# A change to a kernel

A Trainium2 kernel in raw Bass. Each change is traced through the code before it is run; then its result is given, and at the end why.

## The inputs

From the reference program:

~~~python
kernel_name = 'mk_metaformer_d1_conv_nchw512_r4_4e329b'
~~~

The reference program's inputs, by name, type and shape:

~~~text
x: float32 [4, 128, 32, 32]
L0_conv_w_scale1: float32 [32, 128, 1, 1]
L0_conv_gn1_g: float32 [32]
L0_conv_gn1_b: float32 [32]
L0_conv_w_cata: float32 [9, 32, 3, 3]
L0_conv_w_catb: float32 [9, 32, 3, 3]
L0_conv_w_catc: float32 [9, 32, 3, 3]
L0_conv_w_catd: float32 [9, 32, 3, 3]
L0_conv_w_scale2: float32 [32, 160, 1, 1]
L0_conv_gn2_g: float32 [32]
L0_conv_gn2_b: float32 [32]
L0_conv_w_scale3: float32 [128, 32, 1, 1]
L0_conv_gn3_g: float32 [128]
L0_conv_gn3_b: float32 [128]
L0_ffn_gate_w: float32 [8, 128]
L0_ffn_w1: float32 [8, 512, 128]
L0_ffn_b1: float32 [8, 512]
L0_ffn_w2: float32 [8, 128, 512]
L0_ffn_b2: float32 [8, 128]
~~~

## The kernel

This version passes the check below. Parts that the changes do not touch are left out, as marked.

~~~python
from contextlib import ExitStack
import concourse.bass as bass
import numpy as np
from concourse import mybir
from concourse.alu_op_type import AluOpType as ALU
ACT = mybir.ActivationFunctionType
F32 = mybir.dt.float32
F16 = mybir.dt.float16
I32 = mybir.dt.int32
U32 = mybir.dt.uint32
AX_X = mybir.AxisListType.X
P = 128
B, C, HH, WW = 4, 128, 32, 32
HW = HH * WW
T = B * HW
CI = 32
KK = 9
# ... lines 18 to 20 left out
WP = HH + 2 * PAD
HALF = HW // 2
RH = HH // 2
PT = HW // P
# ... lines 25 to 33 stand in the diff
SF = 2.0 ** 12
COLS = {}
def _cols():
# ... lines 37 to 51 stand in the diff
    base = COLS["ident"][0]
    def put(name, value, rows=P):
        a, b = COLS[name]
        c32[:rows, a - base:b - base] = value
    put("ident", np.eye(P))
    put("avg", 1.0 / C)
    put("group", np.kron(np.eye(C // 4), np.full((4, 4), 0.25)))
    fold = np.zeros((2, P // 2, B * KK))
    for pair in range(2):
        for w in range(2):
# ... lines 62 to 80 stand in the diff
    with ctx:
        def sb(name, shape, dt=F32):
            return ctx.enter_context(nc.sbuf_tensor(name, shape, dt))
        def sem(name):
            return ctx.enter_context(nc.semaphore(name))
        X = sb("X", [P, T])
# ... lines 87 to 93 stand in the diff
        WCB = sb("WCB", [P, KK, ND, P // 2], F16)
        W2B = sb("W2B", [P, 5, P])
        W3Z = sb("W3Z", [P, B, P])
        MV = sb("MV", [P, 4, HW])
        MSQ, VAR, LOG = MV[:, 0, :], MV[:, 1, :], MV[:, 2:4, :]
        Z = sb("Z", [P, HW])
        RX = sb("RX", [P, 2 * WP * WP])
        XD = RX[:, 0:WP * WP].rearrange("p (h w) -> p h w", w=WP)
        XP = [RX[:, (2 + i) * WP * WP // 2:(3 + i) * WP * WP // 2].bitcast(F16).rearrange("p (h w) -> p h w", w=WP)
# ... lines 103 to 105 left out
        XTL = RX[:, 0:TT * (C + E)].rearrange("p (t n) -> p t n", t=TT)
        st = sb("st", [P, 2, 6])
        aff = sb("aff", [P, 16])
        FE = sb("FE", [P, 2, PT * B * KK])
# ... lines 110 to 116 stand in the diff
        NROW = C
        XN = SCR[:, TT * C:TT * C + TT * NROW].rearrange("p (t n) -> p t n", n=NROW)
        XSQ = PR[:, 0:T // HW, :].rearrange("p a n -> p (a n)")
        Y2 = Z
        Y3_BANK = (0, 2, 6, 0)
        TOKEN_BANK = (5, 2, 3)
        OHN = 16
        OHR = SCR[:, 0:TT * C].bitcast(F16).rearrange("p (m r n) -> p m r n", r=P, n=OHN)
        OHQ = PR[:, :, :].rearrange("p a n -> p (a n)")[:, 0:3 * TT * NQ].bitcast(F16).rearrange(
            "p (m v q n) -> p m v q n", v=3, q=NQ, n=OHN)
        WIDE = RX[:, TT * (C + E):2 * WP * WP].bitcast(F16)
        IOTA_R = WIDE[:, 0:P * OHN].rearrange("p (r n) -> p r n", n=OHN)
        YIN = SCR[:, 0:2 * TT * C].rearrange("p (j t c) -> p j t c", j=2, c=C)
        CMB = PR[:, 0:2, :].rearrange("p s (i n) -> p s i n", n=C)
        OUT = PR[:, 2:4, :]
        st3 = sb("st3", [P, B, 2, 6])
        mv3 = sb("mv3", [P, 10, B])
        st4 = sb("st4", [P, TT, 6])
        ts = sb("ts", [P, 4, TT])
        gw = sb("gw", [P, 9, TT])
# ... lines 137 to 160 stand in the diff
        def prm_(name):
            a, b = COLS[name]
            return prm[:, a:b]
        def k16_(name):
            a, b = C16[name]
            return k16[:, a:b]
        def bank(i, n=512):
            return PS[:, i, 0:n]
        def banks2(i):
            return PS[:, i:i + 2, :].rearrange("p a n -> p (a n)")
# ... lines 171 to 194 left out
        oh_done, ohp_done, wide_done, gscale_done = sem("oh_done"), sem("ohp_done"), sem("wide_done"), sem("gscale_done")
# ... lines 196 to 201 left out
        tstat_done, tvar_done, tstd_done, taff_done = sem("tstat_done"), sem("tvar_done"), sem("tstd_done"), sem("taff_done")
        xn_done, rows_out = sem("xn_done"), [sem(f"rows_out{b}") for b in range(B)]
        gsub_done, gexp_done = sem("gsub_done"), sem("gexp_done")
        mask_done, rank_done = sem("mask_done"), sem("rank_done")
# ... lines 206 to 218 stand in the diff
        dve_step, pool_step = sem("dve_step"), sem("pool_step")
        out_done = [sem(f"out_done{b}") for b in range(B)]
        pool_held = sem("pool_held")
        PLAN = ('SsDssEsss', 'SsDssEsss', 'SsDssEsss', 'SPsPsDsPE')
# ... lines 223 to 241 left out
                if kind == "P":
                    ACCUMULATE.append((2 * n + 3 + h, d, n, h))
                if n % KK == KK - 1:
                    ACCUMULATE.append((2 * n + h + (14 if d < ND - 1 else 4), d, "S", h))
# ... lines 246 to 260 stand in the diff
            sp.dma_start(prm[:, :], small).then_inc(small_in, 16)
            for b in (1, 3):
                sp.dma_start(X[:, b * HW:(b + 1) * HW], x[b]).then_inc(x_in[b], 16)
            sp.dma_start(WALL[:, 0:E // 2, :], experts[:, 0:E // 2, :]).then_inc(w_in[0], 16)
            for b in range(B):
                sp.wait_ge(xn_done, PT * (b + 1))
                sp.dma_start(xr[b * HW:(b + 1) * HW, :].rearrange("(i p) n -> p i n", p=P),
                             XN[:, b * PT:(b + 1) * PT, :]).then_inc(rows_out[b], 16)
# ... lines 269 to 279 stand in the diff
                    sp.dma_start(out[b][:, h * HALF:(h + 1) * HALF],
                                 OUT[:, b % 2, h * HALF:(h + 1) * HALF]).then_inc(out_done[b], 16)
            for b in range(B):
                sp.wait_ge(out_done[b], 32)
        @block.gpsimd
        def _(pool):
# ... lines 286 to 288 left out
            for d in range(ND):
                for n in range(d * KK, (d + 1) * KK):
                    if PLAN[d][n % KK] == "s":
# ... lines 292 to 294 left out
                        nc.gpsimd.tensor_tensor(SUM2[:, d % 2, :], SUM2[:, d % 2, :], product_buffer(n),
                                                ALU.add).then_inc(ring_used, 1)
            steps = [0]
            def chain(ins):
                steps[0] += 1
                ins.then_inc(pool_step, 1)
                pool.wait_ge(pool_step, steps[0])
            def token_variance(b):
# ... lines 303 to 310 left out
                nc.gpsimd.tensor_scalar(ts[:, 1, s], ts[:, 1, s], 1.0 / C, LN_T_EPS, ALU.mult,
                                        ALU.add).then_inc(tvar_done, 1)
# ... lines 313 to 315 left out
                nc.gpsimd.tensor_tensor(nb[:, s], ts[:, 2, s], rN[:, s], ALU.mult).then_inc(taff_done, 1)
            pool.wait_ge(logit_done, ND)
            nc.gpsimd.tensor_copy(IOTA_R, k16_("iota").unsqueeze(2).to_broadcast([P, P, OHN])).then_inc(wide_done, 1)
            s = slice(HW, 2 * HW)
            pool.wait_ge(r3_done, 2)
            nc.gpsimd.tensor_tensor(X[:, s], X[:, s], R3[:, 1, :], ALU.add).then_inc(x1_done[1], 1)
# ... lines 322 to 324 left out
            nc.gpsimd.tensor_tensor(gw[:, 2, :], gw[:, 2, :], rN, ALU.mult).then_inc(gscale_done, 1)
            pool.wait_ge(gexp_done, 1)
            nc.gpsimd.tensor_scalar(gw[:, 4, :], gw[:, 3, :], 1.0, None, ALU.add).then_inc(gscale_done, 1)
            pool.wait_ge(gates_done, 1)
            nc.gpsimd.tensor_tensor(gates[:, 1, :], gw[:, 3, :], gates[:, 0, :], ALU.mult).then_inc(gates_done, 1)
            for b in range(B):
                pool.wait_ge(rows_out[b], 16)
            def gather(q):
                if q >= NR and q % 2 == 0:
                    pool.wait_ge(xt_done, (q - NR) // 2 + 1)
                    pool.sem_inc(pool_held, 1)
                nc.gpsimd.indirect_dma_start(GX[:, q % NR, :], None, xr, bass.IndirectOffsetOnAxis(
                    ap=dsti[:, 1, q:q + 1].bitcast(U32), axis=0)).then_inc(g_in[q % NR], 16)
            def scatter(q):
                if q % 2 == 0:
# ... lines 340 to 357 stand in the diff
            def inverse_std(out_, var, done):
                steps[0] += 1
                nc.scalar.activation(out_, var, ACT.Ln).then_inc(ln_done, 1)
                act.wait_ge(ln_done, steps[0])
                nc.scalar.activation(out_, out_, ACT.Exp, scale=-0.5).then_inc(done, 1)
            nc.scalar.preload_act_table_set("natural_log_exp_and_others")
            for b in (0, 2):
                act.dma_start(X[:, b * HW:(b + 1) * HW], x[b]).then_inc(x_in[b], 16)
            act.dma_start(k16[:, :], c16).then_inc(c16_in, 16)
            act.dma_start(WALL[:, E // 2:E, :], experts[:, E // 2:E, :]).then_inc(w_in[1], 16)
            for b in range(B):
                act.wait_ge(x_in[b], 16)
                nc.scalar.activation(XSQ[:, b * HW:(b + 1) * HW], X[:, b * HW:(b + 1) * HW],
                                     ACT.Square).then_inc(xsq_done, 1)
            for h in range(2):
                act.wait_ge(mean_done, h + 1)
                nc.scalar.activation(MSQ[:, h * HALF:(h + 1) * HALF], bank(h), ACT.Square).then_inc(mean2_done, 1)
# ... lines 375 to 382 left out
            nc.scalar.activation(XD[(slice(None),) + inner], plane(Z[:, :]), ACT.Relu,
                                 bias=aff[:, 5:6], scale=aff[:, 4:5]).then_inc(xd_done, 1)
            r = HI[1]
            nc.scalar.activation(XP[1][(r,) + inner], plane(Z[r, :]), ACT.Relu,
                                 bias=aff[r, 7:8], scale=aff[r, 6:7]).then_inc(xh_done, 1)
            def evacuate_logits(d):
# ... lines 389 to 391 left out
                for h in range(2):
                    nc.scalar.activation(LOG[:, d % 2, h * HALF:(h + 1) * HALF], PS[:, h, :],
                                         ACT.Copy, scale=1.0 / (SX * SW)).then_inc(log_done, 1)
            def exponential(d):
# ... lines 396 to 398 left out
                nc.scalar.activation(FHL[:, d, :, 0], FE[:, d % 2, :], ACT.Copy).then_inc(fhi_done, 1)
            def evacuate_filters(d):
                act.wait_ge(ft_done, d + 1)
                nc.scalar.activation(FT[0:8 * KK, d, :], PS[0:8 * KK, 5, :].bitcast(F16), ACT.Copy).then_inc(ftc_done, 1)
# ... lines 403 to 409 left out
            nc.scalar.activation(Y2[:, :], banks2(6), ACT.Relu, bias=aff[:, 5:6], scale=aff[:, 4:5]).then_inc(y2_done, 1)
            def relu3(images):
                part = slice(images[0], images[-1] + 1)
# ... lines 413 to 415 left out
                for b in images:
                    nc.scalar.activation(R3[:, b, :], banks2(Y3_BANK[b]), ACT.Relu,
                                         bias=mv3[:, 8, b:b + 1], scale=mv3[:, 7, b:b + 1]).then_inc(r3_done, 1)
            def evacuate_tokens(b, groups=range(PT // 2)):
                for g in (b * PT // 2 + i for i in groups):
                    act.wait_ge(tok_done, g + 1)
                    nc.scalar.activation(XTL[:, 2 * g:2 * g + 2, :].rearrange("p a n -> p (a n)"),
                                         PS[:, TOKEN_BANK[g % 3], 0:2 * (C + E)], ACT.Copy).then_inc(tokc_done, 1)
# ... lines 424 to 426 left out
            def token_norm(b, tiles=range(PT)):
                act.wait_ge(taff_done, b + 1)
                for t in (b * PT + i for i in tiles):
                    nc.scalar.activation(XN[:, t, 0:C], XTL[:, t, 0:C], ACT.Identity, bias=nb[:, t:t + 1],
                                         scale=rN[:, t:t + 1]).then_inc(xn_done, 1)
# ... lines 432 to 437 left out
            for i in range(PT // 2):
# ... lines 439 to 444 left out
            nc.scalar.activation(gw[:, 3, :], gw[:, 2, :], ACT.Exp).then_inc(gexp_done, 1)
            act.wait_ge(gscale_done, 2)
            nc.scalar.activation(gw[:, 4, :], gw[:, 4, :], ACT.Ln).then_inc(gexp_done, 1)
            act.wait_ge(gexp_done, 2)
# ... lines 449 to 477 stand in the diff
                        t = b * PT + h * PT // 2 + i
                        last = nc.scalar.activation(GY[:, (n % 2) * PT // 2 + i, :], YIN[:, 0, t, :], ACT.Copy,
                                                    scale=gates[:, 0, t:t + 1])
                    last.then_inc(gated_done, 1)
        @block.vector
        def _(dve):
            steps = [0]
            def chain(ins):
# ... lines 486 to 491 stand in the diff
            dve.wait_ge(wmean_done, 1)
            nc.vector.tensor_tensor(WC1[:, :], prm_("w1"), bank(7, CI), ALU.subtract).then_inc(wc_ready, 1)
            nc.vector.tensor_tensor(RG[:, P:P + E], prm_("gate"), PS[:, 7, CI:CI + E], ALU.subtract).then_inc(wc_ready, 1)
            chain(nc.vector.tensor_scalar(WCS[:, 0, :], prm_("wcat"), SW, None, ALU.mult))
            chain(nc.vector.scalar_tensor_tensor(WCS[:, 1, :], prm_("wcat"), SW, WCS[:, 0, :], ALU.mult, ALU.subtract))
            dve.wait_ge(zero_done, 6)
            for b in range(B):
# ... lines 499 to 503 left out
                w2 = prm_("w2").rearrange("p (s o) -> p s o", s=5)
                nc.vector.tensor_copy(W2B[rows, 0, b * CI:(b + 1) * CI], w2[rows, 0, :]).then_inc(w2b_ready, 1)
                nc.vector.tensor_scalar(W2B[rows, 1:5, b * CI:(b + 1) * CI], w2[rows, 1:5, :], 1.0 / SF, None,
                                        ALU.mult).then_inc(w2b_ready, 1)
                nc.vector.tensor_copy(W3Z[rows, b, :], prm_("w3")[rows, :]).then_inc(w3z_ready, 1)
            for h in range(2):
# ... lines 510 to 512 left out
                nc.vector.scalar_tensor_tensor(VAR[:, s], bank(4 + h), LN_C_EPS, MSQ[:, s], ALU.add,
                                               ALU.subtract).then_inc(var_done, 1)
# ... lines 515 to 522 left out
            nc.vector.tensor_scalar(aff[:, 1:2], aff[:, 1:2], GN_EPS, None, ALU.add).then_inc(gvar_done, 1)
# ... lines 524 to 527 left out
            nc.vector.tensor_scalar(aff[:, 6:8], aff[:, 4:6], SX, None, ALU.mult).then_inc(gaff_done, 1)
# ... lines 529 to 531 left out
            for i in range(2):
# ... lines 533 to 535 left out
                nc.vector.scalar_tensor_tensor(XP[i][(LO[i],) + inner], XD[r], SX, XP[i][r], ALU.mult,
                                               ALU.subtract).then_inc(xl_done, 1)
            def softmax(d, step):
# ... lines 539 to 541 left out
                if step == 0:
                    dve.wait_ge(tlog_done, d + 1)
                    nc.vector.tensor_reduce(m, tl, AX_X, ALU.max).then_inc(fmax_done, 1)
                if step == 1:
                    dve.wait_ge(fmax_done, d + 1)
                    nc.vector.tensor_tensor(fe, tl, wide, ALU.subtract).then_inc(fsub_done, 1)
                if step == 2:
                    dve.wait_ge(fexp_done, d + 1)
                    nc.vector.tensor_reduce(m, fe, AX_X, ALU.add).then_inc(fsum_done, 1)
# ... lines 551 to 553 left out
                if step == 4:
                    dve.wait_ge(frec_done, d + 1)
                    nc.vector.scalar_tensor_tensor(fe, fe, SF, wide, ALU.mult, ALU.mult).then_inc(fn_done, 1)
                if step == 5:
                    dve.wait_ge(fhi_done, d + 1)
                    nc.vector.tensor_tensor(FHL[:, d, :, 1], FE[:, d % 2, :], FHL[:, d, :, 0], ALU.subtract).then_inc(fhl_done, 1)
            for step in range(6):
                softmax(0, step)
            for n in range(NPR):
# ... lines 563 to 573 left out
                for h in range(2):
# ... lines 575 to 577 left out
                    nc.vector.tensor_tensor(plane(buffer[:, h * HALF:(h + 1) * HALF]),
                                            tap_view(XD, DILS[d], k, h * RH, RH),
                                            plane(bank(FB_BANK[(2 * n + h) % 3])), ALU.mult).then_inc(prod_done, 1)
                if kind == "E":
                    dve.wait_ge(prod_done, 2 * n + 2)
                    nc.vector.tensor_tensor(SUM1[:, d % 2, :], SUM1[:, d % 2, :], OWN, ALU.add).then_inc(own_used, 1)
# ... lines 584 to 587 left out
            nc.vector.tensor_scalar(aff[:, 1:2], aff[:, 1:2], GN_EPS, None, ALU.add).then_inc(gn2v_done, 1)
# ... lines 589 to 591 left out
            nc.vector.tensor_tensor(aff[:, 5:6], gn[:, 3:4], aff[:, 5:6], ALU.subtract).then_inc(gn2a_done, 1)
            def channel_stats(b):
                dve.wait_ge(y3_done, b + 1)
                for h in range(2):
                    last = nc.vector.bn_stats(st3[:, b, h, :], bank(Y3_BANK[b] + h))
                chain(last)
                chain(nc.vector.bn_aggr(mv3[:, 0:2, b], st3[:, b, :, :].rearrange("p a b -> p (a b)")))
            def channel_squares(a, b):
                m = mv3[:, :, a:b]
                chain(nc.vector.tensor_tensor(m[:, 2, :], m[:, 0, :], m[:, 0, :], ALU.mult))
                nc.vector.tensor_tensor(m[:, 1, :], m[:, 1, :], m[:, 2, :], ALU.add).then_inc(gs_done, b - a)
            def group_norm3(a, b):
# ... lines 604 to 607 left out
                nc.vector.scalar_tensor_tensor(m[:, 4, :], m[:, 3, :], GN_EPS, m[:, 4, :], ALU.add,
                                               ALU.subtract).then_inc(gn3v_done, b - a)
# ... lines 610 to 612 left out
                nc.vector.tensor_scalar(m[:, 8, :], m[:, 8, :], -1.0, gn[:, 5:6], ALU.mult,
                                        ALU.add).then_inc(gn3a_done, b - a)
            def residual(b):
                s = slice(b * HW, (b + 1) * HW)
                dve.wait_ge(r3_done, b + 1)
                nc.vector.tensor_tensor(X[:, s], X[:, s], R3[:, b, :], ALU.add).then_inc(x1_done[b], 1)
            def token_stats(b):
                for i in range(PT):
                    if i % 2 == 0:
                        dve.wait_ge(tokc_done, (b * PT + i) // 2 + 1)
                    last = nc.vector.bn_stats(st4[:, b * PT + i, :], XTL[:, b * PT + i, 0:C])
                last.then_inc(tstat_done, 1)
# ... lines 625 to 640 left out
            zeros, sl = g8[:, 5, :], g8[:, 0, :]
            before = flat8[:, 6 * E * TT:7 * E * TT + 1]
            def choose(a, b):
# ... lines 644 to 647 left out
                def largest(L, top, first, onehot):
# ... lines 649 to 651 left out
                    chain(nc.vector.tensor_reduce(first[:, a:b], code[:, a:b, :], AX_X, ALU.min))
                    chain(nc.vector.tensor_tensor(onehot[:, a:b, :], code[:, a:b, :], wide(first), ALU.is_equal))
                dve.wait_ge(tokc_done, b // 2)
                raw = XTL[:, a:b, C:C + E]
                largest(raw, gw[:, 1, :], gw[:, 6, :], oh1)
                chain(nc.vector.scalar_tensor_tensor(L[:, a:b, :], oh1[:, a:b, :], -1e30, raw, ALU.mult, ALU.add))
# ... lines 658 to 660 left out
            choose(0, 2 * PT)
            token_stats(2)
            choose(2 * PT, TT)
            et = "p (e t) -> p t e"
            nc.vector.tensor_tensor(mask16[:, :].rearrange(et, e=E), oh1, oh2, ALU.add).then_inc(mask_done, 1)
            nc.vector.tensor_tensor(gw[:, 2, :], gw[:, 5, :], gw[:, 1, :], ALU.subtract).then_inc(gsub_done, 1)
            token_stats(3)
            dve.wait_ge(rank_done, 1)
            dve.wait_ge(zeros_done, 2)
# ... lines 670 to 684 stand in the diff
            chain(nc.vector.tensor_copy(si[:, 0, :], slot[:, :]))
            chain(nc.vector.tensor_scalar(si[:, 1, :], si[:, 0, :], 7, None, ALU.arith_shift_right))
            nc.vector.tensor_scalar(si[:, 2, :], si[:, 0, :], P - 1, None, ALU.bitwise_and).then_inc(si_done, 1)
            nc.vector.tensor_copy(q16[:, :], si[:, 1, :]).then_inc(qr_done, 1)
# ... lines 689 to 692 left out
            for m in range(2 * TT // OHN):
                s = slice(m * OHN, (m + 1) * OHN)
                def over(v, k):
                    return v.unsqueeze(1).to_broadcast([P, k, OHN])
                nc.vector.tensor_tensor(OHQ[:, m, 2, :, :], IOTA_R[:, 0:NQ, :], over(q16[:, s], NQ),
                                        ALU.is_equal).then_inc(oh_done, 1)
                nc.vector.tensor_tensor(OHR[:, m, :, :], IOTA_R, over(r16[:, s], P), ALU.is_equal).then_inc(ohr_done, 1)
# ... lines 700 to 751 stand in the diff
                            last = nc.vector.scalar_tensor_tensor(CMB[:, b % 2, h * PT // 2 + i, :], YIN[:, 1, t, :],
                                                                  gates[:, 1, t:t + 1], GY[:, h * PT // 2 + i, :],
                                                                  ALU.mult, ALU.add)
                        last.then_inc(comb_done, 1)
                if b >= 1:
# ... lines 757 to 759 left out
                    for h in range(2):
                        dve.wait_ge(ot_done, 2 * c + h + 1)
                        nc.vector.tensor_tensor(OUT[:, c % 2, h * HALF:(h + 1) * HALF], bank(2 * (c % 2) + h),
                                                X[:, c * HW + h * HALF:c * HW + (h + 1) * HALF], ALU.add).then_inc(fin_done, 1)
        @block.tensor
        def _(pe):
            pe.wait_ge(small_in, 16)
            nc.tensor.matmul(bank(7, CI + E), prm_("avg"), prm[:, COLS["w1"][0]:COLS["gate"][1]],
                             start=True, stop=True).then_inc(wmean_done, 1)
            def per_image(first_bank, lhs, rhs, done, wait=None):
                for h in range(2):
                    for b in range(B):
                        if wait:
                            wait(b)
                        last = nc.tensor.matmul(PS[b * CI:(b + 1) * CI, first_bank + h, :], lhs,
                                                rhs[:, b * HW + h * HALF:b * HW + (h + 1) * HALF], start=True, stop=True)
                    last.then_inc(done, 1)
            per_image(0, prm_("avg")[:, 0:CI], X, mean_done, lambda b: pe.wait_ge(x_in[b], 16))
            per_image(4, prm_("avg")[:, 0:CI], XSQ, msq_done, lambda b: pe.wait_ge(xsq_done, b + 1))
# ... lines 779 to 782 left out
                    nc.tensor.matmul(bank(b), k16_("ident"), k16_("sel")[:, 0:HALF], start=True, stop=True)
            def logits(d, tap):
                if tap == 0 and d >= 1:
                    pe.wait_ge(log_done, 2 * d)
                for h in range(2):
                    for i, t in enumerate(XP):
                        if d == 0 and tap == 0 and h == 0:
                            pe.wait_ge(xl_done, i + 1)
                        last = nc.tensor.matmul(PS[i * (P // 2):(i + 1) * (P // 2), h, :], WCB[:, tap, d, :],
                                                tap_view(t, DILS[d], tap, h * RH, RH), start=(tap == 0), stop=(tap == KK - 1))
                if tap == KK - 1:
                    last.then_inc(logit_done, 1)
            def turn_logits(d, i):
# ... lines 796 to 799 left out
                last = nc.tensor.matmul(PS[:, 5, i * B * KK:(i + 1) * B * KK], LOG[:, d % 2, i * P:(i + 1) * P],
                                        prm_("fold"), start=True, stop=True)
                if i == PT - 1:
                    last.then_inc(tlog_done, 1)
            def turn_filters(d):
                pe.wait_ge(fhl_done, d + 1)
                w = 2 * B * KK
                for i in range(PT):
                    last = nc.tensor.transpose(PS[0:w, 5, i * (P // 2):(i + 1) * (P // 2)].bitcast(F16),
                                               FHL[:, d, :, :].rearrange("p a b -> p (a b)")[:, i * w:(i + 1) * w],
                                               k16_("ident"))
                last.then_inc(ft_done, 1)
            def spread(g):
# ... lines 813 to 818 left out
                nc.tensor.matmul(bank(FB_BANK[g % 3]), k16_("sel")[0:8 * KK, k * P:(k + 1) * P],
                                 FT[0:8 * KK, d, h * HALF:(h + 1) * HALF], start=True, stop=True).then_inc(fb_done, 1)
# ... lines 821 to 839 left out
            for h in range(2):
                last = nc.tensor.matmul(bank(6 + h), W2B[:, 0, :], tap_view(XD, 1, KK // 2, h * RH, RH),
                                        start=True, stop=False)
            last.then_inc(acc_done, 1)
# ... lines 844 to 849 left out
            for g in range(ACCUMULATE[-1][0] + 1):
# ... lines 851 to 855 left out
                d, at = divmod(g, 2 * KK)
# ... lines 857 to 864 left out
            def third_conv(b):
# ... lines 866 to 871 left out
                for h in range(2):
                    last = nc.tensor.matmul(bank(Y3_BANK[b] + h), W3Z[:, b, :], Y2[:, h * HALF:(h + 1) * HALF],
                                            start=True, stop=True)
                last.then_inc(y3_done, 1)
# ... lines 876 to 879 left out
            def tokens(b):
                pe.wait_ge(x1_done[b], 1)
                for g in range(b * PT // 2, (b + 1) * PT // 2):
# ... lines 883 to 886 left out
                    for i in range(2):
                        t = 2 * g + i
                        last = nc.tensor.matmul(PS[:, TOKEN_BANK[g % 3], i * (C + E):(i + 1) * (C + E)],
                                                X[:, t * P:(t + 1) * P], RG[:, :], start=True, stop=True)
                    last.then_inc(tok_done, 1)
# ... lines 892 to 902 left out
            nc.tensor.matmul(bank(0, E * TT), k16_("before"), mask16[:, :], start=True, stop=True)
            nc.tensor.matmul(bank(1, E * TT), k16_("ones"), mask16[:, :], start=True, stop=True).then_inc(rank_done, 1)
            for n in range(2 * TT):
                m = n // OHN
                if n % OHN == 0:
                    for ready in (ohp_done, ohr_done, ohq_done):
                        pe.wait_ge(ready, m + 1)
                last = nc.tensor.matmul(bank(4, 2 * NQ), OHR[:, m, :, n % OHN], OHQ[:, m, 0:2, :, n % OHN],
# ... lines 911 to 948 stand in the diff
                for h in range(2):
                    pe.wait_ge(comb_done, 2 * b + h + 1)
                    for i in range(PT // 2):
                        last = nc.tensor.transpose(PS[:, 2 * (b % 2) + h, i * P:(i + 1) * P],
                                                   CMB[:, b % 2, h * PT // 2 + i, :], prm_("ident"))
                    last.then_inc(ot_done, 1)
def kernel(**inputs):
    import concourse.bacc as _bacc
    from concourse.bass_utils import run_bass_kernel_spmd as _run
    a = {k.replace("L0_", ""): np.asarray(v) for k, v in inputs.items()}
    rep = lambda v: np.tile(v, (B, 1))
    col = lambda v, n: np.tile(v.reshape(-1, 1), (n, 1))
    wcat = np.stack([a[f"conv_w_cat{s}"].reshape(KK, CI, KK).transpose(1, 2, 0) for s in "abcd"], 2)
    c32, c16 = shape_constants()
    small = np.concatenate([
        col(a["conv_gn1_g"], B), col(a["conv_gn1_b"], B), col(a["conv_gn2_g"], B), col(a["conv_gn2_b"], B),
        col(a["conv_gn3_g"], 1), col(a["conv_gn3_b"], 1),
        a["conv_w_scale1"].reshape(CI, C).T, a["ffn_gate_w"].T,
        rep(wcat.reshape(CI, -1)),
        rep(a["conv_w_scale2"].reshape(CI, 5, CI).transpose(2, 1, 0).reshape(CI, -1)),
        rep(a["conv_w_scale3"].reshape(C, CI).T),
        c32], 1)
    arrays = {
        "x": a["x"].reshape(B, C, HW), "small": small, "c16": c16,
        "experts": np.concatenate([
# ... lines 974 to 980 stand in the diff
    aps = {k: nc.dram_tensor(k, v.shape, mybir.dt.from_np(v.dtype), kind="ExternalInput").ap() for k, v in arrays.items()}
    out = nc.dram_tensor("out", [B, C, HW], F32, kind="ExternalOutput").ap()
    build(nc, out=out, **aps)
    r = _run(nc, [arrays], core_ids=[0])
    return r.results[0]["out"].reshape(B, C, HH, WW)
~~~

## The check

Each version is built for the chip and then run in the instruction-level simulator with its race detector on. The run must end, and the outputs must be finite and agree with the reference within bounds. A version can fail by a data race, a semaphore race, a deadlock, NaN or inf, wrong values, a read of memory that it has not written, or a refusal by the build. The simulator fills memory that was never written with NaN and refuses most reads of bytes that still belong to an earlier tile.

## Change 1, to the kernel above

~~~diff
--- before.py
+++ after.py
@@ -25,9 +25,9 @@
 TT = T // P
 E, HID = 8, 512
 HC = HID // P
-PAIR = 2 * P
-NJ = (2 * T + E * (PAIR - 1)) // PAIR
-NQ = 2 * NJ
+NQ = 2 * TT
+STEP = 2 * P
+NJ = (2 * T + E * (STEP - 1)) // STEP
 LN_C_EPS, GN_EPS, LN_T_EPS = 1e-6, 1e-5, 1e-5
 SX = 2.0 ** 7
 SW = 2.0 ** 8
@@ -37,15 +37,15 @@
     at = 0
     for name, n in (("gn", 6), ("w1", CI), ("gate", E), ("wcat", KK * ND * KK), ("w2", 5 * CI),
                     ("w3", C), ("ident", P), ("avg", P), ("group", P), ("fold", 4 * KK), ("iota8", E),
-                    ("iotaq", NQ), ("row1", 1)):
+                    ("count", NJ), ("row", 1)):
         COLS[name] = (at, at + n)
         at += n
     return at
 NS = _cols()
-WX = {"w1": (0, HID), "w2": (HID, 2 * HID), "b1": (2 * HID, 2 * HID + HC), "b2": (2 * HID + HC, 2 * HID + HC + C)}
+WX = {"w1": (0, HID), "w2": (HID, 2 * HID), "b1": (2 * HID, 2 * HID + HC), "b2": (2 * HID + HC, 2 * HID + HC + 1)}
 NWX = WX["b2"][1]
 C16 = {"ident": (0, P), "before": (P, 2 * P), "ones": (2 * P, 3 * P), "iota": (3 * P, 4 * P),
-       "iotaq": (4 * P, 4 * P + NQ), "sel": (4 * P + NQ, 4 * P + NQ + KK * P)}
+       "sel": (4 * P, 4 * P + KK * P)}
 NC16 = C16["sel"][1]
 def shape_constants():
     c32 = np.zeros((P, NS - COLS["ident"][0]), np.float32)
@@ -62,19 +62,18 @@
             fold[pair, 2 * KK * w:2 * KK * (w + 1), 2 * KK * pair:2 * KK * (pair + 1)] = np.eye(2 * KK)
     put("fold", fold.reshape(P, B * KK))
     put("iota8", np.arange(E))
-    put("iotaq", np.arange(NQ))
-    put("row1", np.arange(1, P + 1)[:, None])
+    put("count", np.arange(1, NJ + 1))
+    put("row", np.arange(P)[:, None])
     c16 = np.zeros((P, NC16), np.float16)
     c16[:, 0:P] = np.eye(P)
     c16[:, P:2 * P] = np.triu(np.ones((P, P)), 1)
     c16[:, 2 * P:3 * P] = 1.0
     c16[:, 3 * P:4 * P] = np.arange(P)
-    c16[:, 4 * P:4 * P + NQ] = np.arange(NQ)
     sel = np.zeros((B, KK, 2, KK, B, CI), np.float16)
     for b in range(B):
         for k in range(KK):
             sel[b, k, :, k, b, :] = 1.0
-    c16[:B * KK * 2, 4 * P + NQ:] = sel.reshape(B * KK * 2, KK * P)
+    c16[:B * KK * 2, 4 * P:] = sel.reshape(B * KK * 2, KK * P)
     return c32, c16
 def build(nc, x, small, c16, experts, out):
     ctx = ExitStack()
@@ -87,7 +86,7 @@
         prm = sb("prm", [P, NS])
         k16 = sb("k16", [P, NC16], F16)
         WALL = sb("WALL", [P, E, NWX])
-        SCR = sb("SCR", [P, 2 * TT * C + NWX])
+        SCR = sb("SCR", [P, 2 * TT * C + STEP])
         RG = sb("RG", [P, P + E])
         WC1 = sb("WC1", [P, CI])
         WCS = sb("WCS", [P, 2, KK * ND * KK], F16)
@@ -110,7 +109,8 @@
         mx = sb("mx", [P, ND, PT * B])
         FHL = sb("FHL", [P, ND, PT * B * KK, 2], F16)
         FT = sb("FT", [P, ND, HW], F16)
-        PR = sb("PR", [P, 8, HW])
+        PRF = sb("PRF", [P, 8 * HW + STEP])
+        PR = PRF[:, 0:8 * HW].rearrange("p (a n) -> p a n", a=8)
         DIRECT = MV[:, 0:2, :]
         SUM1, SUM2, RING, OWN = PR[:, 0:2, :], PR[:, 2:4, :], PR[:, 4:7, :], PR[:, 7, :]
         R3 = PR[:, 0:4, :]
@@ -137,24 +137,26 @@
         rN, nb = gw[:, 0, :], ts[:, 3, :]
         g8 = FT[:, :, :].rearrange("p d n -> p (d n)").bitcast(F32).rearrange("p (k n) -> p k n", k=8)
         mask16 = sb("mask16", [P, E * TT], F16)
-        e8 = sb("e8", [P, 3, E])
+        e8 = sb("e8", [P, 4, E])
         e8i = sb("e8i", [P, 2, E], I32)
         si = sb("si", [P, 3, 2 * TT], I32)
         slot = sb("slot", [P, 2 * TT])
         q16, r16 = sb("q16", [P, 2 * TT], F16), sb("r16", [P, 2 * TT], F16)
-        ge = FHL[:, :, :, :].rearrange("p d g v -> p (d g v)").bitcast(F32)[:, 0:NQ * E]
-        eid = sb("eid", [P, NQ])
-        eidi = sb("eidi", [P, NQ], I32)
-        dst = sb("dst", [P, 2, NQ])
+        ge = FHL[:, :, :, :].rearrange("p d g v -> p (d g v)").bitcast(F32)[:, 0:2 * NJ * E].rearrange(
+            "p (v n) -> p v n", v=2)
+        at = sb("at", [P, 4, NJ])
+        ati = sb("ati", [P, 2, NJ], I32)
+        dst = sb("dst", [P, NQ])
         dsti = sb("dsti", [P, 3, NQ], I32)
         gates = sb("gates", [P, 2, TT])
         NR = 8
-        WE = SCR[:, TT * C:TT * C + 4 * NWX].rearrange("p (s n) -> p s n", s=4)
-        GX = PR[:, 6:8, :].rearrange("p s n -> p (s n)")[:, 0:NR * NROW].rearrange("p (r n) -> p r n", r=NR)
-        XT = MV[:, 1, :].rearrange("p (s n) -> p s n", s=4)
+        NWE = 4
+        GX = RX[:, 0:NR * C].rearrange("p (r n) -> p r n", r=NR)
+        YS = RX[:, NR * C:2 * NR * C].rearrange("p (r n) -> p r n", r=NR)
+        WE = RX[:, 2 * NR * C:2 * NR * C + NWE * NWX].rearrange("p (s n) -> p s n", s=NWE)
+        XTA, YTA = SCR, PRF
         GF = MV[:, 2:4, :]
         GY = MV[:, 0, :].rearrange("p (s n) -> p s n", n=C)
-        YS = PR[:, 5, :].rearrange("p (r n) -> p r n", r=NR)
         PS = ctx.enter_context(nc.psum_tensor("PS", [P, 8, 512], F32))
         xr = nc.dram_tensor("token_rows", [T, NROW], F32).ap()
         yr = nc.dram_tensor("expert_rows", [2 * T, C], F32).ap()
@@ -206,13 +208,13 @@
         scatter_ready = sem("scatter_ready")
         zeros_done, si_done = sem("zeros_done"), sem("si_done")
         qr_done, ohr_done, ohq_done = sem("qr_done"), sem("ohr_done"), sem("ohq_done")
-        dest_done, eid_done = sem("dest_done"), sem("eid_done")
+        dest_done, steps_done, pad_done = sem("dest_done"), sem("steps_done"), sem("pad_done")
         we_ready = sem("we_ready")
         gather_ready = sem("gather_ready")
         g_in = [sem(f"g_in{j}") for j in range(8)]
         y_out = [sem(f"y_out{j}") for j in range(8)]
         xt_done, xtc_done, h_done, gelu_done = sem("xt_done"), sem("xtc_done"), sem("h_done"), sem("gelu_done")
-        y_done, ys_done = sem("y_done"), sem("ys_done")
+        y_done, yt_done, to_done, ys_done = sem("y_done"), sem("yt_done"), sem("to_done"), sem("ys_done")
         y_in = [sem(f"y_in{i}") for i in range(2 * B)]
         comb_done, ot_done, fin_done = sem("comb_done"), sem("ot_done"), sem("fin_done")
         gates_done, gated_done = sem("gates_done"), sem("gated_done")
@@ -246,15 +248,33 @@
         ACCUMULATE.sort(key=lambda a: a[0])
         def accumulated(d, what):
             return 2 + [a[1:] for a in ACCUMULATE].index((d, what, 1))
-        TLEAD, OLAG = 2, 1
-        WLEAD = 2
-        SLAG = 8
+        NPAIR = NQ // 2
+        OLAG, WLEAD = 1, 2
+        SPILL = E - 1
+        TURN_OUT_LAG = SPILL + 2
+        AHEAD = 30
+        def turned_by(j):
+            if j < 0:
+                return 2
+            lead = 2 + min(3, j // 3) if j < 12 else max(2, 5 - (j - 8) // 4)
+            return max(turned_by(j - 1), min(NPAIR, j + 1 + lead))
         def part(j, name):
             a, b = WX[name]
-            return WE[:, j % 4, a:b]
-        def hidden_out(j, c):
-            at = (c % 2) * PAIR
-            return PS[:, 2 + 2 * (j % 2) + c // 2, at:at + PAIR]
+            return WE[:, j % NWE, a:b]
+        def first_layer(j, c):
+            at = (c % 2) * STEP
+            return PS[:, 2 + 2 * (j % 2) + c // 2, at:at + STEP]
+        IN, OUT_T = PS[:, 0, 0:STEP], PS[:, 1, 0:STEP]
+        def second_layer(j):
+            return PS[:, 6 + j % 2, 0:STEP]
+        def column(engine, j):
+            return nc.values_load(ati[0:1, 1, j:j + 1], engines=(engine,), min_val=0, max_val=2 * T - 1,
+                                  skip_runtime_bounds_check_because="a step begins at a slot of its expert")
+        def load_outputs(engine, b, h):
+            t0 = b * PT + h * PT // 2
+            engine.dma_start(YIN[:, :, t0:t0 + PT // 2, :].rearrange("p c t n -> p c (t n)"),
+                             yr.rearrange("(p c t) n -> p c (t n)", c=2, t=TT)[:, :, t0 * C:(t0 + PT // 2) * C]
+                             ).then_inc(y_in[2 * b + h], 16)
         block = ctx.enter_context(nc.Block())
         @block.sync
         def _(sp):
@@ -269,11 +289,7 @@
             for j in range(NR):
                 sp.wait_ge(y_out[j], 16 * ((NQ - 1 - j) // NR + 1))
             for b in range(B):
-                for h in range(2):
-                    t0 = b * PT + h * PT // 2
-                    for c in range(2):
-                        sp.dma_start(YIN[:, c, t0:t0 + PT // 2, :], yr[c * T + t0 * P:c * T + t0 * P + HALF, :].rearrange(
-                            "(i p) n -> p i n", p=P)).then_inc(y_in[2 * b + h], 16)
+                load_outputs(sp, b, 0)
             for b in range(B):
                 for h in range(2):
                     sp.wait_ge(fin_done, 2 * b + h + 1)
@@ -340,18 +356,17 @@
                     pool.wait_ge(ys_done, q // 2 + 1)
                     pool.sem_inc(pool_held, 1)
                 nc.gpsimd.indirect_dma_start(yr, bass.IndirectOffsetOnAxis(ap=dsti[:, 2, q:q + 1].bitcast(U32), axis=0),
-                                             YS[:, q % NR, :], None, bounds_check=2 * T - 1,
-                                             oob_is_err=False).then_inc(y_out[q % NR], 16)
+                                             YS[:, q % NR, :], None).then_inc(y_out[q % NR], 16)
             pool.wait_ge(gather_ready, 1)
             pool.sem_inc(pool_held, 1)
-            for q in range(NQ + SLAG):
+            for q in range(NQ + AHEAD):
                 if q < NQ:
                     gather(q)
-                if q == SLAG:
+                if q == AHEAD:
                     pool.wait_ge(scatter_ready, 1)
                     pool.sem_inc(pool_held, 1)
-                if q >= SLAG:
-                    scatter(q - SLAG)
+                if q >= AHEAD:
+                    scatter(q - AHEAD)
         @block.scalar
         def _(act):
             steps = [0]
@@ -449,29 +464,32 @@
             nc.scalar.activation(gates[:, 0, :], gw[:, 4, :], ACT.Exp, scale=-1.0).then_inc(gates_done, 1)
             for m in range(2 * TT // OHN):
                 act.wait_ge(oh_done, m + 1)
-                nc.scalar.activation(OHQ[:, m, 1, :, :], OHQ[:, m, 2, :, :], ACT.Copy, scale=prm_("row1")).then_inc(ohp_done, 1)
+                nc.scalar.activation(OHQ[:, m, 1, :, :], OHQ[:, m, 2, :, :], ACT.Copy, scale=prm_("row")).then_inc(ohp_done, 1)
             nc.scalar.preload_act_table_set("gelu_and_others")
-            def turned(j):
-                act.wait_ge(xt_done, j + 1)
-                nc.scalar.activation(XT[:, j % 4, :], PS[:, j % 2, 0:PAIR], ACT.Copy).then_inc(xtc_done, 1)
+            def turned(k):
+                act.wait_ge(xt_done, k + 1)
+                nc.scalar.activation(XTA[:, k * STEP:(k + 1) * STEP], IN, ACT.Copy).then_inc(xtc_done, 1)
             def gelu(j):
                 act.wait_ge(h_done, j + 1)
                 for c in range(HC):
-                    last = nc.scalar.activation(GF[:, j % 2, c * PAIR:(c + 1) * PAIR], hidden_out(j, c),
+                    last = nc.scalar.activation(GF[:, j % 2, c * STEP:(c + 1) * STEP], first_layer(j, c),
                                                 ACT.Gelu, bias=part(j, "b1")[:, c:c + 1])
                 last.then_inc(gelu_done, 1)
-            for j in range(TLEAD):
-                turned(j)
+            for k in range(turned_by(-1)):
+                turned(k)
             for j in range(NJ):
                 gelu(j)
-                if j + TLEAD < NJ:
-                    turned(j + TLEAD)
+                for k in range(turned_by(j - 1), turned_by(j)):
+                    turned(k)
             act.wait_ge(gates_done, 2)
-            act.wait_ge(y_done, NJ)
+            for j in range(NR):
+                act.wait_ge(y_out[j], 16 * ((NQ - 1 - j) // NR + 1))
+            for b in range(B):
+                load_outputs(act, b, 1)
             for b in range(B):
                 for h in range(2):
                     n = 2 * b + h
-                    act.wait_ge(y_in[n], 32)
+                    act.wait_ge(y_in[n], 16)
                     if n >= 2:
                         act.wait_ge(comb_done, n - 1)
                     for i in range(PT // 2):
@@ -486,6 +504,7 @@
                 steps[0] += 1
                 ins.then_inc(dve_step, 1)
                 dve.wait_ge(dve_step, steps[0])
+            nc.vector.memset(XTA[:, 2 * T:2 * T + STEP], 0.0).then_inc(pad_done, 1)
             dve.wait_ge(small_in, 16)
             a, g = COLS["w1"][0], COLS["gate"][0]
             nc.vector.tensor_copy(RG[:, 0:P], prm_("ident"))
@@ -670,15 +689,7 @@
             chain(nc.vector.tensor_tensor_scan(before[:, 1:], bank(1, E * TT), zeros, 0.0, ALU.add, ALU.max))
             by_e = lambda v: v.rearrange("p (e t) -> p e t", e=E)
             begin, ends = by_e(before[:, :-1])[:, :, 0], by_e(before[:, 1:])[:, :, TT - 1]
-            ntl, tend, off = (e8[:, k, :] for k in range(3))
-            chain(nc.vector.scalar_tensor_tensor(e8i[:, 0, :], ends, float(PAIR - 1), begin, ALU.add, ALU.subtract))
-            chain(nc.vector.tensor_scalar(e8i[:, 1, :], e8i[:, 0, :], 8, None, ALU.arith_shift_right))
-            chain(nc.vector.tensor_scalar(ntl, e8i[:, 1, :], 2.0, None, ALU.mult))
-            chain(nc.vector.tensor_tensor_scan(tend, ntl, ntl, 0.0, ALU.add, ALU.max))
-            chain(nc.vector.tensor_tensor(off, tend, ntl, ALU.subtract))
-            chain(nc.vector.scalar_tensor_tensor(off, off, float(P), begin, ALU.mult, ALU.subtract))
             chain(nc.vector.tensor_tensor(sl, before[:, :-1], bank(0, E * TT), ALU.add))
-            chain(nc.vector.tensor_tensor(by_e(sl), by_e(sl), off.unsqueeze(2).to_broadcast([P, E, TT]), ALU.add))
             for c, oh in enumerate((oh1, oh2)):
                 chain(nc.vector.tensor_tensor(code, oh, sl.rearrange(et, e=E), ALU.mult))
                 chain(nc.vector.tensor_reduce(slot[:, c * TT:(c + 1) * TT], code, AX_X, ALU.add))
@@ -700,52 +711,70 @@
                 dve.wait_ge(oh_done, m + 1)
                 nc.vector.tensor_tensor(OHQ[:, m, 0, :, :], OHQ[:, m, 2, :, :], over(k16_("iota")[:, s], NQ),
                                         ALU.mult).then_inc(ohq_done, 1)
-            gq = ge[:, :].rearrange("p (q e) -> p q e", e=E)
-            chain(nc.vector.tensor_tensor(gq, prm_("iotaq").unsqueeze(2).to_broadcast([P, NQ, E]),
-                                          tend.unsqueeze(1).to_broadcast([P, NQ, E]), ALU.is_ge))
-            chain(nc.vector.tensor_reduce(eid[:, :], gq, AX_X, ALU.add))
-            nc.vector.tensor_scalar(eidi[:, :], eid[:, :], float(E - 1), None, ALU.min).then_inc(eid_done, 1)
+            size, nst, tend, short = (e8[:, k, :] for k in range(4))
+            chain(nc.vector.tensor_tensor(size, ends, begin, ALU.subtract))
+            chain(nc.vector.tensor_scalar(e8i[:, 0, :], size, float(STEP - 1), None, ALU.add))
+            chain(nc.vector.tensor_scalar(e8i[:, 1, :], e8i[:, 0, :], 8, None, ALU.arith_shift_right))
+            chain(nc.vector.tensor_copy(nst, e8i[:, 1, :]))
+            chain(nc.vector.tensor_tensor_scan(tend, nst, nst, 0.0, ALU.add, ALU.max))
+            chain(nc.vector.scalar_tensor_tensor(short, nst, -float(STEP), size, ALU.mult, ALU.add))
+            step = at[:, 0, :]
+            chain(nc.vector.tensor_scalar(step, prm_("count"), tend[:, E - 1:E], -1.0, ALU.min, ALU.add))
+            past, gone = (ge[:, v, :].rearrange("p (q e) -> p q e", e=E) for v in range(2))
+            chain(nc.vector.tensor_tensor(past, step.unsqueeze(2).to_broadcast([P, NJ, E]),
+                                          tend.unsqueeze(1).to_broadcast([P, NJ, E]), ALU.is_ge))
+            chain(nc.vector.tensor_tensor(gone, past, short.unsqueeze(1).to_broadcast([P, NJ, E]), ALU.mult))
+            chain(nc.vector.tensor_reduce(at[:, 1, :], past, AX_X, ALU.add))
+            chain(nc.vector.tensor_reduce(at[:, 2, :], gone, AX_X, ALU.add))
+            nc.vector.tensor_scalar(ati[:, 0, :], at[:, 1, :], float(E - 1), None, ALU.min).then_inc(steps_done, 1)
+            nc.vector.scalar_tensor_tensor(ati[:, 1, :], step, float(STEP), at[:, 2, :], ALU.mult, ALU.add).then_inc(steps_done, 1)
             dve.wait_ge(dest_done, 1)
-            chain(nc.vector.tensor_copy(dst[:, 0, :], PS[:, 4, NQ:2 * NQ]))
-            chain(nc.vector.scalar_tensor_tensor(dst[:, 1, :], bank(4, NQ), float(P), dst[:, 0, :], ALU.mult, ALU.add))
-            chain(nc.vector.tensor_scalar(dsti[:, 0, :], dst[:, 1, :], -1.0, 0.0, ALU.add, ALU.max))
+            chain(nc.vector.tensor_copy(dst[:, :], PS[:, 4, NQ:2 * NQ]))
+            chain(nc.vector.scalar_tensor_tensor(dsti[:, 0, :], bank(4, NQ), float(P), dst[:, :], ALU.mult, ALU.add))
             nc.vector.tensor_scalar(dsti[:, 1, :], dsti[:, 0, :], T - 1, None, ALU.bitwise_and).then_inc(gather_ready, 1)
-            chain(nc.vector.tensor_scalar(dst[:, 0, :], dst[:, 1, :], 1.0, 4.0 * T, ALU.is_lt, ALU.mult))
-            nc.vector.scalar_tensor_tensor(dsti[:, 2, :], dst[:, 1, :], -1.0, dst[:, 0, :], ALU.add,
+            nc.vector.scalar_tensor_tensor(dsti[:, 2, :], dst[:, :], float(2 * TT), bank(4, NQ), ALU.mult,
                                            ALU.add).then_inc(scatter_ready, 1)
             def finish(j):
                 dve.wait_ge(y_done, j + 1)
-                s = 2 * j % NR
-                if 2 * j >= NR:
+                s = column(mybir.EngineType.DVE, j)
+                nc.vector.tensor_scalar(YTA[:, bass.ds(s, STEP)], second_layer(j), part(j, "b2"), None,
+                                        ALU.add).then_inc(yt_done, 1)
+            def turned_out(k):
+                s = 2 * k % NR
+                dve.wait_ge(to_done, k + 1)
+                if 2 * k >= NR:
                     for r in (s, s + 1):
-                        dve.wait_ge(y_out[r], 16 * (2 * j // NR))
-                nc.vector.tensor_tensor(YS[:, s:s + 2, :], PS[:, 6 + j % 2, 0:2 * C].rearrange("p (i n) -> p i n", i=2),
-                                        part(j, "b2").unsqueeze(1).to_broadcast([P, 2, C]), ALU.add).then_inc(ys_done, 1)
+                        dve.wait_ge(y_out[r], 16 * (2 * k // NR))
+                nc.vector.tensor_copy(YS[:, s:s + 2, :].rearrange("p r n -> p (r n)"), OUT_T).then_inc(ys_done, 1)
             def take_expert(j):
-                if j >= 4:
-                    dve.wait_ge(ys_done, j - 3)
-                e = nc.values_load(eidi[0:1, 2 * j:2 * j + 1], engines=(mybir.EngineType.DVE,), min_val=0, max_val=E - 1,
+                if j >= NWE:
+                    dve.wait_ge(yt_done, j - NWE + 1)
+                e = nc.values_load(ati[0:1, 0, j:j + 1], engines=(mybir.EngineType.DVE,), min_val=0, max_val=E - 1,
                                    skip_runtime_bounds_check_because="a minimum with E - 1 bounds it")
-                nc.vector.tensor_copy(WE[:, j % 4, :], WALL[:, bass.ds(e, 1), :].rearrange("p e n -> p (e n)")).then_inc(we_ready, 1)
+                nc.vector.tensor_copy(WE[:, j % NWE, :], WALL[:, bass.ds(e, 1), :].rearrange("p e n -> p (e n)")).then_inc(we_ready, 1)
             for w in range(2):
                 dve.wait_ge(w_in[w], 16)
-            dve.wait_ge(eid_done, 1)
+            dve.wait_ge(steps_done, 2)
             for b in range(B):
                 dve.wait_ge(rows_out[b], 16)
             for j in range(WLEAD):
                 take_expert(j)
             for j in range(NJ + OLAG):
+                if j >= OLAG:
+                    finish(j - OLAG)
+                if 0 <= j - TURN_OUT_LAG < NPAIR:
+                    turned_out(j - TURN_OUT_LAG)
                 if j + WLEAD < NJ:
                     take_expert(j + WLEAD)
-                if j >= OLAG:
-                    finish(j - OLAG)
+            for k in range(NJ + OLAG - TURN_OUT_LAG, NPAIR):
+                turned_out(k)
             dve.wait_ge(gates_done, 2)
             for b in range(B + 1):
                 if b < B:
                     if b >= 2:
                         dve.wait_ge(ot_done, 2 * (b - 1))
                     for h in range(2):
-                        dve.wait_ge(y_in[2 * b + h], 32)
+                        dve.wait_ge(y_in[2 * b + h], 16)
                         dve.wait_ge(gated_done, 2 * b + h + 1)
                         for i in range(PT // 2):
                             t = b * PT + h * PT // 2 + i
@@ -911,38 +940,54 @@
                                         start=(n == 0), stop=(n == 2 * TT - 1))
             last.then_inc(dest_done, 1)
             keep_busy(16, 7)
-            def turn(j):
+            def turn_in(k):
+                if k >= 1:
+                    pe.wait_ge(xtc_done, k)
                 for i in range(2):
-                    q = 2 * j + i
+                    q = 2 * k + i
                     pe.wait_ge(g_in[q % NR], 16 * (q // NR + 1))
-                    last = nc.tensor.transpose(PS[:, j % 2, i * P:(i + 1) * P], GX[:, q % NR, :], prm_("ident"))
+                    last = nc.tensor.transpose(IN[:, i * P:(i + 1) * P], GX[:, q % NR, :], prm_("ident"))
                 last.then_inc(xt_done, 1)
             def hidden(j):
                 pe.wait_ge(we_ready, j + 1)
-                pe.wait_ge(xtc_done, j + 1)
+                pe.wait_ge(xtc_done, min(j + 1, NPAIR))
+                s = column(mybir.EngineType.PE, j)
                 for c in range(HC):
-                    last = nc.tensor.matmul(hidden_out(j, c), part(j, "w1")[:, c * P:(c + 1) * P],
-                                            XT[:, j % 4, :], start=True, stop=True)
+                    last = nc.tensor.matmul(first_layer(j, c), part(j, "w1")[:, c * P:(c + 1) * P],
+                                            XTA[:, bass.ds(s, STEP)], start=True, stop=True)
                 last.then_inc(h_done, 1)
             def output(j):
                 pe.wait_ge(gelu_done, j + 1)
                 if j >= 2:
-                    pe.wait_ge(ys_done, j - 1)
+                    pe.wait_ge(yt_done, j - 1)
+                for c in range(HC):
+                    last = nc.tensor.matmul(second_layer(j), part(j, "w2")[:, c * C:(c + 1) * C],
+                                            GF[:, j % 2, c * STEP:(c + 1) * STEP], start=(c == 0), stop=(c == HC - 1))
+                last.then_inc(y_done, 1)
+            def turn_out(k):
+                pe.wait_ge(yt_done, min(k + SPILL + 1, NJ))
+                if k >= 1:
+                    pe.wait_ge(ys_done, k)
                 for i in range(2):
-                    for c in range(HC):
-                        a = c * PAIR + i * P
-                        last = nc.tensor.matmul(PS[:, 6 + j % 2, i * C:(i + 1) * C], GF[:, j % 2, a:a + P],
-                                                part(j, "w2")[:, c * C:(c + 1) * C], start=(c == 0), stop=(c == HC - 1))
-                last.then_inc(y_done, 1)
-            for j in range(TLEAD):
-                turn(j)
+                    q = 2 * k + i
+                    last = nc.tensor.transpose(OUT_T[:, i * P:(i + 1) * P], YTA[:, q * P:(q + 1) * P], prm_("ident"))
+                last.then_inc(to_done, 1)
+            pe.wait_ge(pad_done, 1)
+            pe.wait_ge(steps_done, 2)
+            for k in range(turned_by(-1)):
+                turn_in(k)
             for j in range(NJ + OLAG):
                 if j < NJ:
                     hidden(j)
-                if j + TLEAD < NJ:
-                    turn(j + TLEAD)
                 if j >= OLAG:
                     output(j - OLAG)
+                if 0 <= j - TURN_OUT_LAG < NPAIR:
+                    turn_out(j - TURN_OUT_LAG)
+                if j < NJ:
+                    for k in range(turned_by(j - 1), turned_by(j)):
+                        turn_in(k)
+            for k in range(NJ + OLAG - TURN_OUT_LAG, NPAIR):
+                turn_out(k)
             for b in range(B):
                 if b >= 2:
                     pe.wait_ge(fin_done, 2 * (b - 1))
@@ -974,7 +1019,7 @@
             a["ffn_w1"].transpose(2, 0, 1),
             a["ffn_w2"].reshape(E, C, HC, P).transpose(3, 0, 2, 1).reshape(P, E, HID),
             a["ffn_b1"].reshape(E, HC, P).transpose(2, 0, 1),
-            np.tile(a["ffn_b2"].reshape(1, E, C), (P, 1, 1))], 2),
+            a["ffn_b2"].T.reshape(C, E, 1)], 2),
     }
     arrays = {k: np.ascontiguousarray(v) for k, v in arrays.items()}
     nc = _bacc.Bacc("TRN2", target_bir_lowering=False, num_devices=1)
~~~

### Trace

1. Hunks in order.
- Constants: `NQ` 78→64, `STEP`=256, `NJ`=(8192+2040)//256=39.
- `COLS`, `WX`, `C16`: `count`, `row` (now 0-based); `b2` one column, `NWX`=1029; `iotaq` removed.
- `SCR` becomes 8192+256; `PRF` 8192+256, `PR` a view of it.
- `e8`, `ge`, `at`, `ati`, `dst` reshaped; `GX`, `YS`, `WE` move into `RX`; `XTA`=`SCR`, `YTA`=`PRF`.
- New semaphores `steps_done`, `pad_done`, `yt_done`, `to_done`.
- Helpers: `turned_by`, `IN` bank 0, `OUT_T` bank 1, `second_layer` banks 6/7, `column`, `load_outputs`; `AHEAD`=30, `TURN_OUT_LAG`=9.
- SP and ACT load `YIN`, one DMA per (b,h), waits 16.
- Pool: bounds check dropped, scatter lag 30.
- DVE: pad memset, compact slots, step table, `finish`, `turned_out`, loop order.
- PE: `turn_in`, `hidden`, `output`, `turn_out`, loop order.
- Host: `b2` transposed.

2. Space and aliases. `RX` use is 2048+4·1029=6164 words. `RX` already holds `XTL` (32·136=4352) plus `IOTA_R` (1024 words); whether 2·WP² reaches 6164 depends on `PAD`, which is left out. `WALL` shrinks 8·127 words and `SCR` about 900; growth is 256 words. `OHQ` 3·32·64=6144 fits. `YIN` ends at 8192, so `XTA[:, 8192:8448]` is touched only by the memset and `hidden`, ordered by `pad_done`.

3. Does `GX` (words 0..1023 of `XTL`) overwrite live data? Gathers follow `rows_out` (after `token_norm`) and `gather_ready`, which DVE raises after `choose` and `token_stats`. Pool's own `token_variance` precedes them. `WE` covers 2048..6164, including `IOTA_R`, read by DVE before its later `chain` waits. `take_expert` also waits `rows_out`. `XTA` overwrites `OHR` and `XN`; `turned` follows `xt_done`, which follows gathers, which follow `dest_done` and `rows_out`. `YTA` overwrites `OHQ`; `finish` follows `y_done`. All are ordered.

4. Index values. `dst` = source partition p, bank 4 first half = n (0..63). `dsti0`=n·128+p, masked by 4095 gives token. `dsti2`=p·64+n matches `(p c t)` with n=c·32+t. All 8192 slots are filled, so the scatter stays in range and writes every `yr` row.

5. What does `hidden(j)` read? `XTA[:, bass.ds(s, STEP)]` with s = 256·step + sum of `short` of past experts, each `short` in −255..0. So s ≤ 256j and the read ends at most at 256(j+1), which lies in pairs ≤ j. `pe.wait_ge(xtc_done, min(j + 1, NPAIR))` covers exactly those. For j≥31 all 32 pairs are done, and overrun reaches at most 8191+256 < 8448, in the pad. Concurrent `turned(k)` with k>j writes columns ≥256(j+1), disjoint from the actual read.

6. `turn_out(k)` reads `YTA` columns 256k..256k+511... corrected: q=2k,2k+1 gives 256k..256k+255. It waits `yt_done` ≥ k+8, steps 0..k+7 finished. Step j starts at s ≥ 256j − 255·7 since at most 7 experts are past. Step k+8: s ≥ 256k+2048−1785 = 256k+263, beyond the pair. Repeated steps: `step`=min(count, tend7)−1 repeats the last real step J, whose s ≥ 8192−256 when expert 7 is not empty; it rewrites pair 31 only (s≥7936). `turn_out(31)` waits min(39,39)=39, all finished. Every slot in pair k is written by a step with s ≤ 256k+255, so j ≤ k+7.

7. Spill overwrite: an expert's last step writes past its end; the next expert's first step rewrites those columns later. Two DVE `finish` writes overlap, write after write on one engine. Between `finish(j)` and `finish(j+1)` lies `take_expert`, and `finish(j+1)` waits `y_done` j+2. Is completion of `finish(j)` implied? `output(j+1)` waits `yt_done` ≥ j, only `finish(j-1)`. Through `we_ready`: `hidden(j+1)` needs `take_expert(j+1)`, issued in trip j−1, before `finish(j)` in trip j+1. No semaphore orders them. The Trainium skill, "PSUM — Partial Sum Buffer", states the VectorE queue is strict FIFO; the "VectorE: DVE Perf Modes" page warns only about read after write. Values land in order; a detector flag on this same-engine overlap remains possible. In trips j≥… `take_expert(j+2)` waits `yt_done` ≥ j−1 in trip j, which covers `finish(j-2)`, again one short. This stays an open risk.

8. Deadlock check, schedule. `turned_by`: −1→2, 0→3, 1→4, 2→5, 3→7, 4→8, 5→9, 6→11, 7→12, 8→13, 9→15, 10→16, 11→17; j=12: lead 4→17; 16: lead 3→21 held from 15 (20)... 16+1+3=20, so 20; 20→23; 29→32. Always ≥ j+2 until 32, so `hidden(j+1)` finds its pair. Pool: `gather(q)` even waits `xt_done` ≥ (q−8)/2+1; `scatter(q−30)` follows gather q and waits `ys_done` ≥ (q−30)/2+1. Pair m gather (q=2m) follows scatter pair m−16, needing `turn_out(m−16)` at PE trip m−7. `turn_in(m)` occurs at trip j with m<turned_by(j) ≤ j+6 , so j ≥ m−5 > m−7. Closed. `turned_out(k)` waits scatter pair k−4, issued after gather pair k+11, needing `turn_in(k+7)`, done by trip k+6 before trip k+9. No cycle.

9. PE trip j: `turn_out(j−9)` waits `yt_done` ≥ j−1, `finish(j−2)` in DVE trip j−1, needing `output(j−2)` earlier. DVE trip j: `finish(j−1)`, `turned_out(j−9)`, `take_expert(j+2)`; `hidden(j+2)` comes later. ACT: `turned(k)` after `gelu(j)`; PE's second `turn_in` in a trip waits `xtc_done`, supplied after `gelu(j)`, which needs only `hidden(j)`. Progress holds.

10. Banks. Bank 0: `turn_in(k)` waits `xtc_done` k. Bank 1: `ys_done` k; the earlier `before` scan precedes `steps_done`. `hidden(j)` reuses banks after `gelu(j−2)`: `output(j−2)` waited `gelu_done` j−1 in the previous trip. `hidden(1)` writes bank 4, read by the `scatter_ready` instruction: `we_ready` 2 comes from later DVE work, FIFO as before. `GF` reuse: `gelu(j)` waits `h_done` j+1, after `output(j−2)` on PE, matmuls completing in order. `output(j)` waits `finish(j−2)`.

11. `WE` slot j%4 rewritten in trip j−2 after `yt_done` j−3, `finish(j−4)` done, implying `output`, `gelu`, `hidden` of j−4. Final transposes to banks 0/1 follow `comb_done`, after all `turned_out`. `YIN` loads overwrite `XTA` after all scatters, which follow `finish(38)`. `CMB` in `PRF` follows `y_in`. ACT's dropped `y_done` wait is implied by the `y_out` waits; `GY` does not alias `GF`.

12. Step table. `ati` row 1 and row 0 both read after `steps_done` 2. `size` plus 255, shift 8, `short`=size−256·nst agree with step 5. `finish` adds per-partition `b2`, matching output channels on partitions; `w2` as `lhsT` has hidden on partitions, as laid out. `finish` writes fp32 SBUF at a register offset, legal.

13. Weighing. No certain fault appears: counts, banks and the wait cycle close. The riskiest new access is the register-offset `YTA` write beside `turn_out`, closed by `pe.wait_ge(yt_done, min(k + SPILL + 1, NJ))`. The overlapping `finish` writes rest on VectorE order alone and could be flagged. The forecast is a pass, with a data race the likeliest alternative.

Verdict before the run: it passes the check (chance of passing: 62 in 100).

### Result

The version failed with a data race.

~~~text
RaceCondition: Single-core race (core 0)
WRITE(PRF) without proper synchronization with prior op WRITE(PRF) which is DVE instruction #289, but this WRITE is only synchronized with DVE instructions through #288.
Prior Instruction I-1931 : DVE TensorScalarPtr out=[dt.float32@PRF_set:R[DVE_tmp_1929][[8448, 128], [1, 256]]] in=[dt.float32@PS_set+3072:[[4096, 128], [1, 256]], dt.float32@RX_set+3076:[[6272, 128], [1, 1]]] op0=AluOpType.add reverse0=False op1=AluOpType.bypass reverse1=False apply_transpose=False is_tensor_scalar_addr=False is_scalar_tensor_tensor=False is_tensor_tensor_scan=False negate_second_output=False  update:S[yt_done]++1
Current Instruction I-1951 : DVE TensorScalarPtr out=[dt.float32@PRF_set:R[DVE_tmp_1949][[8448, 128], [1, 256]]] in=[dt.float32@PS_set+3584:[[4096, 128], [1, 256]], dt.float32@RX_set+4105:[[6272, 128], [1, 1]]] op0=AluOpType.add reverse0=False op1=AluOpType.bypass reverse1=False apply_transpose=False is_tensor_scalar_addr=False is_scalar_tensor_tensor=False is_tensor_tensor_scan=False negate_second_output=False  update:S[yt_done]++1
~~~

## Trying a fix

Step 7 found this. The two `PRF` writes, I-1931 from bank 6 and I-1951 from bank 7, are consecutive `finish` calls whose `YTA` ranges overlap at an expert's spill. #289 goes unwaited; synchronization stops at #288. `finish(j)` must wait for `yt_done` to reach `j`.

~~~diff
--- before.py
+++ after.py
@@ -737,4 +737,6 @@
             def finish(j):
                 dve.wait_ge(y_done, j + 1)
+                if j >= 1:
+                    dve.wait_ge(yt_done, j)
                 s = column(mybir.EngineType.DVE, j)
                 nc.vector.tensor_scalar(YTA[:, bass.ds(s, STEP)], second_layer(j), part(j, "b2"), None,
~~~

Each `finish(j)` now starts after all `j` earlier ones have signalled, so spilled columns and the repeated tail steps are rewritten in a known order. The awaited increments come from instructions already issued ahead on the same queue, so no wait cycle can form, and no space or count changes. The remaining risk is a later fault hidden by this stop, in `turn_out`, the scatters or the `YIN` loads; recounting those found none. Chance of passing: 84 in 100.

The patched version passed the check.

The pass confirms that the wait on `yt_done` closes the reported pair and that no later fault stops the check; the patched version was not run on a chip. The patch cures the fault. It gives up any overlap between the end of one `finish` and the start of the next, also inside an expert, where windows do not overlap. The printed lines show no other place to mend.

## Why change 1 failed

The rule comes from the message: two VectorE writes to the same bytes, with no drain between them, need a semaphore path, even on one engine. Before the change `finish` wrote fixed `YS` slots, and the `y_out` waits guarded their reuse.

The message gives both starts in `PRF` only as registers, so it does not show which steps met. The banks and the `b2` columns put the first write in slot 0 and the second in slot 1 of `WE`, as for `finish(j)` and `finish(j+1)` with j a multiple of 4.

The nearest indirect path stops one instruction short. `output(j+1)` follows `hidden(j+2)`, which waits for `take_expert(j+2)`, issued just before `finish(j)`; that is likely #288.

The spilled columns hold the wrong expert's values, so the order matters. The Trainium skill, "VectorE: DVE Perf Modes", measures stale data for read after write and says that one intervening op removes it; `take_expert` intervenes here in most trips. Harm on a chip from write after write is unsettled and not run.

The trace in hindsight. Step 7 reached the pair and wrote "No semaphore orders them", then "Values land in order" and "This stays an open risk". Step 13 let that stand: the writes "rest on VectorE order alone and could be flagged", yet it forecast a pass. The forecast leaned on a strict FIFO queue to order overlapping writes, although queue order is not a completion wait.

The printed code pointed the other way. `chain` waits on `dve_step` after dependent VectorE instructions, and no path that step 7 counted reached past `finish(j-1)`. Step 6 had also shown repeated last steps rewriting the same columns.

The window arithmetic of steps 5 and 6 holds, and the patched version passed with no second fault.

To carry over. When a change makes successive instructions on one engine write windows at register offsets that can overlap, count whether a semaphore path reaches the immediately preceding write. If every path ends short of it, on VectorE and with no drain between, forecast a race, since this checker did not accept queue order for it.
